# A change to a kernel

A Trainium2 kernel in raw Bass. Each change is traced through the code before it is run; then its result is given, and at the end why.

## The inputs

From the reference program:

~~~python
kernel_name = 'mk_adj_ffn_d2_adj_r2_b4b8c9'
~~~

The reference program's inputs, by name, type and shape:

~~~text
x: float32 [4096, 256]
adj: float32 [4096, 4096]
L0_gnn_W: float32 [256, 256]
L0_gnn_b: float32 [256]
L0_ffn_Wg: float32 [256, 8]
L0_ffn_bg: float32 [8]
L0_ffn_W1: float32 [8, 256, 1024]
L0_ffn_b1: float32 [8, 1024]
L0_ffn_W2: float32 [8, 1024, 256]
L0_ffn_b2: float32 [8, 256]
L1_gnn_W: float32 [256, 256]
L1_gnn_b: float32 [256]
~~~

## The kernel

This version passes the check below. Parts that the changes do not touch are left out, as marked.

~~~python
import concourse.bass as bass
from concourse import mybir
P = 128
T = 4096
NT = T // P
D = 256
DC = D // P
F = 1024
FC = F // P
E = 8
G = 8
NG = NT // G
SWEEP = 1024
NS = T // SWEEP
# ... lines 15 to 21 left out
SLOT = 256
SR = SLOT // P
MAX_SLOTS = (2 * T + E * (SLOT - 1)) // SLOT
MAX_PAIRS = (MAX_SLOTS + 1) // 2
BLOCKS = 2 * MAX_PAIRS * SR
WS = 64.0
# ... lines 28 to 30 left out
F16 = mybir.dt.float16
I32 = mybir.dt.int32
I16 = mybir.dt.int16
ALU = mybir.AluOpType
ACT = mybir.ActivationFunctionType
AX = mybir.AxisListType.X
ds = bass.ds
UNITS = 2 * E * DC
W2_UNIT0 = E * DC
# ... lines 40 to 46 stand in the diff
FLAG = 1.875
SUM_SCALE = 0.25
SUM2_SCALE = 1.0 / 512
W0C = D + 2 + E
class Steps:
    def __init__(self, eng, sem, base=0):
        self.eng, self.sem, self.base, self.n = eng, sem, base, 0
# ... lines 54 to 58 left out
    def link(self, ins):
        self.did(ins)
        self.wait()
def program(nc, x, adjT, W0, b0, Wg, bg, W1, b1t, W2, b2, WL, bL, identity, upper, out):
    ln_rows = nc.dram_tensor("ln_rows", [T + P, ROW], F32, kind="Internal").ap()
    x_rows = nc.dram_tensor("x_rows", [T + P, D], F32, kind="Internal").ap()
# ... lines 65 to 67 left out
    W_AT = X_AT + NT * D * 4 - UNITS * 2 * 1024 * 2
    size = {F32: 4, F16: 2, I32: 4, I16: 2}
    class Region:
        def __init__(self, at, top):
            self.at, self.top = at, top
        def __call__(self, name, shape, dt):
# ... lines 74 to 78 left out
            assert self.at <= self.top, (name, self.at, self.top)
# ... lines 80 to 82 left out
    ident16 = keep("ident16", [P, P], F16)
    before = keep("before", [P, P], F32)
    ones = keep("ones", [P, P], F32)
    before16 = keep("before16", [P, P], F16)
    ones16 = keep("ones16", [P, P], F16)
    zeros16 = keep("zeros16", [P, P], F16)
    bL_all = keep("bL_all", [P, D], F32)
    bg_all = keep("bg_all", [P, E], F32)
    w0s = keep("w0s", [P, 2, DC, W0C], F16)
    wLs = keep("wLs", [P, 2, DC, D], F16)
# ... lines 93 to 95 left out
    val_i = keep("val_i", [P, NT], I32)
    val = keep("val", [P, NT], F32)
    count_i = keep("count_i", [P, P], I32)
    count16 = keep("count16", [P, P], F16)
    spare_i = keep("spare_i", [P, 1], I32)
    spare = keep("spare", [P, 1], F32)
    slots_i = keep("slots_i", [P, 2 * MAX_PAIRS], I32)
    dg = keep("dg", [P, NT], F32)
    r1 = keep("r1", [P, NT], F32)
    b1_sb = keep("b1_sb", [P, E * FC], F32)
# ... lines 106 to 116 left out
    tokens = keep("tokens", [P, BLOCKS + 4 * SR], I32)
    gates = keep("gates", [P, BLOCKS], F32)
    shift1 = gates[:, 0:NT]
    table = keep("table", [P, 64], I32)
# ... lines 121 to 134 left out
    experts = Region(W_AT, end)("experts", [P, UNITS, 2, 1024], F16)
# ... lines 136 to 140 left out
    def w1_part(half, h):
        return w1_flat[:, ds(half * 2 + h, 1), :].rearrange("p a f -> p (a f)")
# ... lines 143 to 147 left out
    pb = [nc.alloc_psum_tensor(f"bank{i}", [P, 512], F32) for i in range(8)]
    sems = {}
    def sem(name):
        if name not in sems:
            sems[name] = nc.alloc_semaphore(name)
        return sems[name]
# ... lines 154 to 160 left out
    def project(pe, dst, hi, lo, cols, w, width):
        k = 0
        for c in range(DC):
            for left, right in ((hi, 0), (lo, 0), (hi, 1)):
                last = pe.matmul(dst, left[:, c, cols], w[:, right, c, 0:width], start=(k == 0), stop=(k == 3 * DC - 1))
# ... lines 166 to 210 left out
    end_at = w("end_at", [P, E], F32)
# ... lines 212 to 220 left out
    past = pb[6][:, P:P + 2 * MAX_PAIRS * E].rearrange("p (s e) -> p s e", e=E)
# ... lines 222 to 229 left out
    place_i = [pb[7][:, (at := next(small)):at + NT].bitcast(I32) for k in range(2)]
    blk_i = [pb[7][:, (at := next(small)):at + NT].bitcast(I32) for k in range(2)]
    need_i = pb[7][:, (at := next(small)):at + E].bitcast(I32)
    need = pb[7][:, (at := next(small)):at + E]
    slots_f = pb[7][:, (at := next(small)):at + 2 * MAX_PAIRS]
# ... lines 235 to 241 left out
    consts = [(before[:, :], upper),
              (bL_all[:, :], bL.rearrange("(a n) -> a n", a=1).partition_broadcast(P)),
              (bg_all[:, :], bg.rearrange("(a n) -> a n", a=1).partition_broadcast(P)),
              (b1_sb[:, :], b1t)]
# ... lines 246 to 254 left out
    for s, at in ((0, range(5, 30, 8)), (1, range(4, 30, 5)), (2, range(4, 30, 5))):
        for j in at:
            UNIT_AT[s, j] = len(UNIT_AT)
    assert len(UNIT_AT) == W2_UNIT0 and NS == 4 and RING == G
# ... lines 259 to 262 left out
    def middle_stage(u):
        return stage[(u - W2_UNIT0) % MIDDLE_RING]
    def place(n):
        return rows_early[:, n % 4, :] if n < NT // 2 else rows_late[:, n - NT // 2, :]
    def out_row(n, first_tile, tiles, table):
        return table[n * P:(n + tiles) * P, :].rearrange("(n p) d -> p n d", p=P)
    def over_tiles(ap):
# ... lines 270 to 286 stand in the diff
        @block.sync
        def _(sp):
            def load_unit(u):
                sp.wait_ge(sem("unit_lo"), u + 1)
                sp.dma_start(unit_f[u % 2][:, :], W1_unit[u]).then_inc(sem(f"unit_loaded{u % 2}"), 16)
            for s in range(NS):
                for j in range(NT):
# ... lines 294 to 296 left out
                    if (s, j) == (0, 3):
                        for dst, src in weights:
                            sp.dma_start(dst, src).then_inc(sem("weights_loaded"), 16)
                    if (s, j) in UNIT_AT:
                        load_unit(UNIT_AT[s, j])
                if s == 0:
                    for dst, src in consts:
                        sp.dma_start(dst, src).then_inc(sem("consts_loaded"), 16)
            def store_x1(g):
                sp.wait_ge(sem("x1_ready"), (g + 1) * G)
                sp.dma_start(x_rows[g * G * P:(g + 1) * G * P, :].rearrange("(n p) d -> p n d", p=P), agg[:, g * G:(g + 1) * G, :]
                             ).then_inc(sem("x1_stored"), 16)
            def store_rows(g):
                sp.wait_ge(sem("rows_lo_ready"), (g + 1) * G)
                k = g * G - NT // 2
                sp.dma_start(ln_rows[g * G * P:(g + 1) * G * P, 0:D].rearrange("(n p) d -> p n d", p=P), rows_late[:, k:k + G, :].bitcast(F32)
                             ).then_inc(sem("late_stored"), 16)
            def load_middle_unit(u):
                k = u - W2_UNIT0
# ... lines 316 to 319 left out
            for k in range(4):
                sp.wait_ge(sem("adj_used"), 3 * NT + 29 + k + RING)
                sp.wait_ge(sem("deg_ready"), 3 * NT + 29 + k + RING)
                load_middle_unit(W2_UNIT0 + k)
            for g in range(2):
                store_x1(g)
            for k in range(4, 6):
                load_middle_unit(W2_UNIT0 + k)
            store_x1(2)
            for k in range(6, 8):
                load_middle_unit(W2_UNIT0 + k)
            store_rows(2)
            store_x1(3)
            for k in range(8, 10):
                load_middle_unit(W2_UNIT0 + k)
# ... lines 335 to 337 left out
            for k in range(UNITS - LATE_UNIT0):
                sp.dma_start(late_stage[k][:, :].rearrange("p (f d) -> p f d", d=D), W2_u[LATE_UNIT0 - W2_UNIT0 + k]
                             ).then_inc(sem("late_loaded"), 16)
            for u in range(W2_UNIT0 + 10, LATE_UNIT0):
                load_middle_unit(u)
            sp.wait_ge(sem("mix_ready"), 1)
            sp.dma_start(ln_rows[0:T, D:ROW].rearrange("(n p) d -> p n d", p=P), mix[:, :, :]
# ... lines 345 to 349 left out
        def _(pool):
# ... lines 351 to 357 left out
            pool.iota(val_i[:, 0:NT // 2], [[P, NT // 2]], base=-T // 2, channel_multiplier=1).then_inc(sem("numbers_set"), 1)
# ... lines 359 to 361 left out
            pool.iota(spare_i[:, :], [[1, 1]], base=T // 2, channel_multiplier=1).then_inc(sem("numbers_set"), 1)
            pool.iota(slots_i[:, :], [[SLOT, 2 * MAX_PAIRS]], base=0, channel_multiplier=0).then_inc(sem("numbers_set"), 1)
# ... lines 364 to 367 left out
            pool.sem_inc(sem("hid_lo_ready"), 2)
# ... lines 369 to 376 left out
            pool.dma_start(ln_rows[T:, :], zrow[:, :]).then_inc(sem("spare_zeroed"), 16)
            pool.dma_start(x_rows[T:, :], zrow[:, 0:D]).then_inc(sem("spare_zeroed"), 16)
# ... lines 379 to 384 left out
            def low_row(n):
                pool.wait_ge(sem("rows_hi_ready"), n + 1)
                pool.tensor_tensor(place(n)[:, D:2 * D], xn8[:, n % G, :], place(n)[:, 0:D], ALU.subtract
                                   ).then_inc(sem("rows_lo_ready"), 1)
            def store_pair(n):
                pool.wait_ge(sem("rows_lo_ready"), n + 2)
                pool.dma_start(ln_rows[n * P:(n + 2) * P, 0:D].rearrange("(n p) d -> p n d", p=P), rows_early[:, n % 4:n % 4 + 2, :].bitcast(F32)
                               ).then_inc(sem(f"early_stored{n // 2 % 2}"), 16)
            pool.wait_ge(sem("unit_lo"), W2_UNIT0 + 2)
# ... lines 394 to 403 left out
            def split_middle(u):
                pool.wait_ge(sem("middle_hi"), 2 * (u - W2_UNIT0) + 2)
                pool.tensor_tensor(experts[:, u, 1, :], middle_stage(u)[:, :], experts[:, u, 0, :], ALU.subtract
                                   ).then_inc(sem("middle_lo"), 1)
            for k in range(4):
                split_middle(W2_UNIT0 + k)
            for n in range(2 * G, 3 * G):
                low_row(n)
            for k in range(4, 6):
                split_middle(W2_UNIT0 + k)
            for n in range(3 * G, NT):
                low_row(n)
            for u in range(W2_UNIT0 + 6, LATE_UNIT0):
# ... lines 417 to 420 left out
            pool.wait_ge(sem("x1_stored"), 16 * NG)
            pool.indirect_dma_start(warm_row[:, :], None, x[:, :], bass.IndirectOffsetOnAxis(ap=spare_i[:, 0:1], axis=0)
                                    ).then_inc(sem("warmed"), 16)
            pool.wait_ge(sem("mix_stored"), 16)
# ... lines 425 to 431 stand in the diff
            v.sem_inc(sem("unit_lo"), 2)
            v.sem_inc(sem("agg_taken"), 4)
            st = Steps(v, sem("v_norm0"))
            var, r, t1, t2, root = norm0
# ... lines 436 to 455 left out
            def rows(g):
                at, tiles = PIECES[g]
                for n in range(at, at + tiles):
                    if n >= XN_RING:
                        v.wait_ge(sem("hid_lo_ready"), n + 1 + 2 - XN_RING)
                    v.tensor_scalar(xn_ring[:, n % XN_RING, :], agg[:, n, :], mv0[:, n, 0:1], r[:, n:n + 1], ALU.subtract, ALU.mult
                                    ).then_inc(sem("xn_ready"), 1)
            def split_unit(u):
                v.wait_ge(sem("unit_hi"), u + 1)
                v.scalar_tensor_tensor(out=unit_out(u, 1), in0=unit_in(u % 2), scalar=WS, in1=unit_out(u, 0),
                                       op0=ALU.mult, op1=ALU.subtract).then_inc(sem("unit_lo"), 1)
            def low_sums(s):
                for k in range(4):
                    ib, c = k // DC, k % DC
                    v.wait_ge(sem("sum_hi_ready"), s * 4 + k + 1)
                    v.scalar_tensor_tensor(out=sum_lo[:, c, ib * HALF_SWEEP:(ib + 1) * HALF_SWEEP], in0=mine(s)[k][:, :],
                                           scalar=SUM_SCALE, in1=sum_hi[:, c, ib * HALF_SWEEP:(ib + 1) * HALF_SWEEP],
                                           op0=ALU.mult, op1=ALU.subtract).then_inc(sem("sum_lo_ready"), 1)
            def take_rows(n):
                bank = other(n // OT + 1)[n % OT % 4]
                v.wait_ge(sem("agg_ps_ready"), n + 1)
                v.tensor_copy(tail[:, n, :], bank[:, D:W0C])
                v.tensor_copy(agg[:, n, :], bank[:, 0:D]).then_inc(sem("agg_taken"), 1)
            def centre_weights():
                v.wait_ge(sem("weights_loaded"), 16 * len(weights))
                v.tensor_tensor(w_f[:, 0, :, :], w_f[:, 0, :, :], w0_end[:, :].unsqueeze(1).broadcast_to([P, DC, D]), ALU.subtract
                                ).then_inc(sem("w0_centred"), 1)
                v.tensor_copy(ident16[:, :], ident[:, :]).then_inc(sem("ident16_ready"), 1)
                v.tensor_tensor(wgx[:, :, :], wg_sb[:, :, :], wg_end[:, :].unsqueeze(1).broadcast_to([P, DC, E]), ALU.subtract
                                ).then_inc(sem("wgx_ready"), 1)
                v.wait_ge(sem("wgx_ready"), 1)
                v.tensor_scalar(wgx16[:, :, 0, :], wgx[:, :, :], WS, None, ALU.mult).then_inc(sem("wgx_ready"), 1)
                v.wait_ge(sem("wgx_ready"), 2)
                v.scalar_tensor_tensor(out=wgx16[:, :, 1, :], in0=wgx[:, :, :], scalar=WS, in1=wgx16[:, :, 0, :],
                                       op0=ALU.mult, op1=ALU.subtract).then_inc(sem("wgx_ready"), 1)
# ... lines 491 to 493 left out
            def split_w0():
                for k, ws in enumerate((w0s, wLs)):
                    v.wait_ge(sem("w_hi_ready"), k + 1)
                    v.scalar_tensor_tensor(out=ws[:, 1, :, 0:D], in0=w_f[:, k, :, :], scalar=WS, in1=ws[:, 0, :, 0:D],
                                           op0=ALU.mult, op1=ALU.subtract).then_inc(sem("w_lo_ready"), 1)
# ... lines 499 to 501 left out
            def split_w0g():
                v.wait_ge(sem("w0g_ps_ready"), 1)
                w0g = pb[7][:, 0:DC * E].rearrange("p (c e) -> p c e", c=DC)
                v.tensor_scalar(w0s[:, 0, :, D + 2:W0C], w0g, WS, None, ALU.mult).then_inc(sem("w0g_ready"), 1)
                v.wait_ge(sem("w0g_ready"), 1)
                v.scalar_tensor_tensor(out=w0s[:, 1, :, D + 2:W0C], in0=w0g, scalar=WS, in1=w0s[:, 0, :, D + 2:W0C],
                                       op0=ALU.mult, op1=ALU.subtract).then_inc(sem("w0g_ready"), 1)
# ... lines 509 to 522 left out
            def take_numbers():
                v.wait_ge(sem("numbers_set"), 6)
                v.wait_ge(sem("consts_loaded"), 16 * len(consts))
                for dst, src in ((val, val_i), (count16, count_i), (spare, spare_i), (before16, before)):
                    v.tensor_copy(dst[:, :], src[:, :]).then_inc(sem("numbers_taken"), 1)
# ... lines 528 to 656 left out
            v.tensor_tensor(gap[:, :], gap_top, best[0][:, :], ALU.subtract).then_inc(sem("gap_ready"), 1)
# ... lines 658 to 667 left out
            st.link(v.tensor_scalar(need_i, running[:, NT, :], float(SLOT - 1), None, ALU.add))
            st.link(v.tensor_single_scalar(need_i, need_i, -SLOT, ALU.bitwise_and))
            st.link(v.tensor_copy(need, need_i))
            st.link(v.tensor_tensor_scan(end_at[:, :], one[:, 0:E], need, 0.0, ALU.mult, ALU.add))
            st.link(v.tensor_tensor(base[:, :], end_at[:, :], need, ALU.subtract))
# ... lines 673 to 679 left out
            for k in range(2):
                st.did(v.tensor_single_scalar(blk_i[k], place_i[k], P.bit_length() - 1, ALU.arith_shift_right))
# ... lines 682 to 716 left out
            st.did(v.scalar_tensor_tensor(out=tokens[:, 0:BLOCKS], in0=found, scalar=float(T // 2), in1=lack,
                                          op0=ALU.add, op1=ALU.add))
            st.did(v.tensor_scalar(tokens[:, BLOCKS:BLOCKS + 4 * SR], spare[:, 0:1].broadcast_to([P, 4 * SR]), float(T // 2), None, ALU.add))
            st.wait()
            v.sem_inc(sem("tokens_ready"), 1)
            st.link(v.tensor_copy(slots_f, slots_i[:, :]))
            st.link(v.tensor_tensor(past, slots_f.unsqueeze(2).broadcast_to([P, 2 * MAX_PAIRS, E]),
# ... lines 724 to 732 stand in the diff
                a.dma_start(agg[:, at:at + tiles, :], x_v[:, at:at + tiles, :]).then_inc(sem(f"x_loaded{g}"), 16)
            a.sem_inc(sem("deg_ready"), RING)
            def row_roots(g):
                at, tiles = PIECES[g]
# ... lines 737 to 742 left out
            def add_degree(s, j):
# ... lines 744 to 747 left out
                if (s, j) in UNIT_AT:
                    u = UNIT_AT[s, j]
                    a.wait_ge(sem(f"unit_loaded{u % 2}"), u // 2 * 16 + 16)
                    a.mul(unit_out(u, 0), unit_in(u % 2), WS).then_inc(sem("unit_hi"), 1)
            def high_sums(s):
# ... lines 753 to 755 left out
                for k in range(4):
                    ib, c = k // DC, k % DC
                    a.activation(sum_hi[:, c, ib * HALF_SWEEP:(ib + 1) * HALF_SWEEP], mine(s)[k][:, :], ACT.Copy,
                                 scale=SUM_SCALE).then_inc(sem("sum_hi_ready"), 1)
# ... lines 760 to 762 left out
            def normalise(n):
                a.wait_ge(sem("shift_ready"), n // G)
                a.wait_ge(sem("rows_lo_ready"), n - G + 1)
                a.activation(xn8[:, n % G, :], agg[:, n, :], ACT.Identity, bias=shift1[:, n:n + 1], scale=r1[:, n:n + 1]
# ... lines 767 to 784 left out
            for j in range(NT):
                next_high_rows(min(NT, 4 + j * 4 // 3), min(NT, 4 + (j + 1) * 4 // 3))
                add_degree(0, j)
                if j == 23:
                    a.wait_ge(sem("b0_loaded"), 16)
                    for k, ws in enumerate((w0s, wLs)):
                        a.mul(ws[:, 0, :, 0:D], w_f[:, k, :, :], WS).then_inc(sem("w_hi_ready"), 1)
# ... lines 792 to 806 left out
            def high_middle(u):
# ... lines 808 to 811 left out
                a.mul(experts[:, u, 0, :], middle_stage(u)[:, :], WS).then_inc(sem("middle_hi"), 1)
                a.mul(middle_stage(u)[:, :], middle_stage(u)[:, :], WS).then_inc(sem("middle_hi"), 1)
# ... lines 814 to 836 left out
            a.wait_ge(sem("middle_lo"), LATE_UNIT0 - W2_UNIT0)
            a.wait_ge(sem("late_loaded"), 16 * (UNITS - LATE_UNIT0))
            for k in range(UNITS - LATE_UNIT0):
                a.mul(experts[:, LATE_UNIT0 + k, 0, :], late_stage[k][:, :], WS).then_inc(sem("late_hi"), 1)
        @block.tensor
        def _(pe):
            pe.sem_inc(sem("adj_used"), RING)
            def tile_sums(s, j):
# ... lines 845 to 847 left out
                for h in range(2):
                    for c in range(DC):
                        for ib in range(IB):
                            last = pe.matmul(mine(s)[ib * DC + c][:, :], feat0[:, j, h, c * P:(c + 1) * P],
                                             adj_0[j % RING][:, ib * HALF_SWEEP:(ib + 1) * HALF_SWEEP],
                                             start=(j == 0 and h == 0), stop=(j == NT - 1 and h == 1))
                last.then_inc(sem("adj_used"), 1)
# ... lines 855 to 857 left out
            def transpose_row(n):
# ... lines 859 to 861 left out
                dst = pb[4 + n % 2][:, 0:D].bitcast(F16).rearrange("p (h c n) -> p h c n", h=2, c=DC)
                for h in range(2):
                    for c in range(DC):
                        last = pe.transpose(dst[:, h, c, :], feat0[:, n, h, c * P:(c + 1) * P], ident16[:, :])
                last.then_inc(sem("xT_ps_ready"), 1)
            def gate_row(n):
                pe.wait_ge(sem("xT_ready"), n + 1)
                k = 0
                for c in range(DC):
                    for h, width in ((0, 2 * E), (1, E)):
                        last = pe.matmul(pb[6][:, n * 2 * E:n * 2 * E + width], xT[n % 2][:, h, c, :],
# ... lines 873 to 875 left out
                last.then_inc(sem("xT_used"), 1)
            def weight_work(j):
                if j == 10:
                    pe.wait_ge(sem("weights_loaded"), 16 * len(weights))
                    for c in range(DC):
                        last = pe.matmul(pb[7][:, 0:E], ones[:, :], wg_sb[:, c, :], start=(c == 0), stop=(c == DC - 1))
                    last.then_inc(sem("wg_sum_ready"), 1)
                if j == 21:
                    pe.wait_ge(sem("b0_loaded"), 16)
                    pe.wait_ge(sem("wgc_ready"), 1)
                    for kc in range(DC):
                        for c in range(DC):
                            last = pe.transpose(pb[7][:, kc * D + c * P:kc * D + (c + 1) * P], w_f[:, 0, c, kc * P:(kc + 1) * P], ident[:, :])
                    last.then_inc(sem("w0T_ps_ready"), 1)
                if j == 30:
                    pe.wait_ge(sem("w0T_ready"), 1)
                    for c in range(DC):
                        for kc in range(DC):
                            last = pe.matmul(pb[7][:, c * E:(c + 1) * E], w0T[:, kc, c * P:(c + 1) * P], wgc[:, kc, :],
                                             start=(kc == 0), stop=(kc == DC - 1))
                    last.then_inc(sem("w0g_ps_ready"), 1)
# ... lines 897 to 943 left out
            for q in range(2 * NT):
                if q % HOTS == 0:
                    pe.wait_ge(sem("hot_ready"), q // HOTS * 2 + 2)
                i, m = q // HOTS % 2, q % HOTS
                pe.matmul(pb[2][:, 0:BLOCKS], row_hot[i][:, m, :], blk_hot[i][:, m, :], start=(q == 0), stop=(q == 2 * NT - 1)
# ... lines 949 to 962 stand in the diff
    with nc.Block() as block:
        @block.sync
        def _(sp):
            sp.dma_start(b2_all[:, :, :].rearrange("p e n -> p (e n)"), b2.rearrange("(a e) n -> a (e n)", a=1).partition_broadcast(P)
                         ).then_inc(sem("b2_loaded"), 16)
            sp.wait_ge(sem("w2_parts"), UNITS - W2_UNIT0)
            for j in range(EARLY):
# ... lines 970 to 1151 stand in the diff
                st.link(v.tensor_scalar(cnt[:, :], tail[:, :, 0], 1.0 / (FLAG * SUM_SCALE), 1.0, ALU.mult, ALU.add))
                v.tensor_scalar(root_in[:, :], cnt[:, :], 1e-30, None, ALU.max).then_inc(sem("cnt_ready"), 1)
            def count_roots():
                v.wait_ge(sem("cnt_root"), 1)
                st.link(v.reciprocal(dinv[:, :], root[:, :]))
# ... lines 1157 to 1160 left out
                st.link(v.scalar_tensor_tensor(out=dinv[:, :], in0=cnt[:, :], scalar=0.0, in1=root[:, :],
                                               op0=ALU.is_gt, op1=ALU.mult))
                st.did(v.tensor_scalar(dinv_y[:, :], dinv[:, :], 1.0 / (YS * FLAG * SUM2_SCALE * WS), None, ALU.mult))
                st.did(v.tensor_scalar(grow[:, :], ident[:, :], 254.0, 1.0, ALU.mult, ALU.add))
                st.link(v.tensor_copy(step16[:, :], step16_i[:, :]))
# ... lines 1166 to 1191 stand in the diff
    agg_lo = w("agg_lo", [P, DC, SWEEP], F16)
    w = Region(W_AT, X_AT)
    adj_g = adj_early + [w(f"adj_g{b}", [P, SWEEP], F32) for b in range(EARLY, RING2)]
    adj_1 = [flags_of(adj_g[b][:, :]) for b in range(RING2)]
    scale = w("scale", [P, G], F32)
    scaled = w("scaled", [P, 2, D], F32)
# ... lines 1198 to 1206 left out
    idx_i = w("idx_i", [P, G, 3], I32)
    val = w("val", [P, G], F32)
    val_i = w("val_i", [P, G], I32)
    sh_i = w("sh_i", [P, 2, G], I32)
# ... lines 1211 to 1214 left out
    res_i = w("res_i", [P, G], I32)
    nib_i = w("nib_i", [P, G, 2], I32)
# ... lines 1217 to 1219 left out
    x2_v = x_rows[0:T, :].rearrange("(n p) d -> p n d", p=P)
    MARK, OP_SHL, OP_SHR, ALU_LO, OUTPUT_LO = 0, 39, 40, 64, 128
    assert ALU_LO + 48 == LOOKED
    GROUPS = ((0, 8), (8, 8), (16, 8), (24, 4), (28, 4))
    LAST_GROUP = len(GROUPS) - 1
    assert sum(tiles for _, tiles in GROUPS) == NT
# ... lines 1226 to 1239 left out
    with nc.Block() as block:
# ... lines 1241 to 1264 left out
        def _(pool):
# ... lines 1266 to 1276 left out
            pool.sem_inc(sem("feat_ready"), 2)
# ... lines 1278 to 1291 left out
        def _(v):
            v.sem_inc(sem("proj_ready"), 4)
            v.sem_inc(sem("x3_ready"), 2)
# ... lines 1295 to 1308 left out
            def low_sums(s):
                for k in range(halves(s) * DC):
                    ib, c = k // DC, k % DC
                    v.wait_ge(sem("agg_hi_ready"), sums_before(s) + k + 1)
                    v.scalar_tensor_tensor(out=agg_lo[:, c, ib * HALF_SWEEP:(ib + 1) * HALF_SWEEP], in0=mine(s)[k][:, :],
                                           scalar=SUM2_SCALE, in1=agg_hi[:, c, ib * HALF_SWEEP:(ib + 1) * HALF_SWEEP],
                                           op0=ALU.mult, op1=ALU.subtract).then_inc(sem("agg_lo_ready"), 1)
# ... lines 1316 to 1374 left out
            for g, (at, tiles) in enumerate(PIECES):
# ... lines 1376 to 1383 left out
                for k in range(tiles):
                    v.wait_ge(sem("feat_ready"), at + k + 1)
                    v.tensor_scalar(scaled[:, (at + k) % 2, :], x_sb[:, at + k, :], mv[:, k, 0:1], scale[:, k:k + 1],
                                    ALU.subtract, ALU.mult).then_inc(sem("scaled_ready"), 1)
# ... lines 1388 to 1400 left out
        def _(a):
            def high_sums(s):
# ... lines 1403 to 1405 left out
                for k in range(halves(s) * DC):
                    ib, c = k // DC, k % DC
                    a.activation(agg_hi[:, c, ib * HALF_SWEEP:(ib + 1) * HALF_SWEEP], mine(s)[k][:, :], ACT.Copy,
                                 scale=SUM2_SCALE).then_inc(sem("agg_hi_ready"), 1)
# ... lines 1410 to 1417 left out
            for g, (at, tiles) in enumerate(PIECES):
                norm_root(a, "n2_", g)
                for n in range(at, at + tiles):
                    a.wait_ge(sem("scaled_ready"), n + 1)
                    a.copy(feat[:, n, 0, :], scaled[:, n % 2, :]).then_inc(sem("feat_hi_ready"), 1)
# ... lines 1423 to 1427 left out
        def _(pe):
            pe.sem_inc(sem("adj_g_used"), RING2)
            def tile_sums(s, j):
# ... lines 1431 to 1436 left out
                for h in range(2):
                    for c in range(DC):
                        for ib in range(halves(s)):
                            last = pe.matmul(mine(s)[ib * DC + c][:, :], feat[:, j, h, c * P:(c + 1) * P],
                                             adj_1[b][:, ib * HALF_SWEEP:(ib + 1) * HALF_SWEEP],
                                             start=(j == 0 and h == 0), stop=(j == NT - 1 and h == 1))
                last.then_inc(sem("adj_g_used"), 1)
# ... lines 1444 to 1484 left out
~~~

## The check

Each version is built for the chip and then run in the instruction-level simulator with its race detector on. The run must end, and the outputs must be finite and agree with the reference within bounds. A version can fail by a data race, a semaphore race, a deadlock, NaN or inf, wrong values, a read of memory that it has not written, or a refusal by the build. The simulator fills memory that was never written with NaN and refuses most reads of bytes that still belong to an earlier tile.

## Change 1, to the kernel above

~~~diff
--- before.py
+++ after.py
@@ -40,7 +40,7 @@
 LATE_UNIT0 = 28
 LATE_ROWS_UNIT = 24
 MIDDLE_RING = 4
-MORE_PAIRS = 2 * MAX_PAIRS
+LAST_SLOT = 2 * MAX_PAIRS
 ROW = D + E
 HOTS = 4
 XN_RING = 8
@@ -270,17 +270,17 @@
         return ap.unsqueeze(1).broadcast_to([P, NT, E])
     def over_experts(ap):
         return ap.unsqueeze(2).broadcast_to([P, NT, E])
-    AHEAD = 4
+    AHEAD = 3
     w = Region(WORK_AT, LATE_AT)
-    rows = [w(f"rows{i}", [P, SR, ROW], F32) for i in range(2)]
+    rows = w("rows", [P, SR, ROW], F32)
     rows_end = w.at
     warm_row = Region(WORK_AT + 8192, LATE_AT)("warm_row", [P, D], F32)
     first_tokens = keep("first_tokens", [P, AHEAD * SR], I32)
-    def gather(pool, i, indices, at):
+    def gather(pool, indices, at):
         for r in range(SR):
-            pool.indirect_dma_start(rows[i][:, r, :], None, ln_rows[:, :],
+            pool.indirect_dma_start(rows[:, r, :], None, ln_rows[:, :],
                                     bass.IndirectOffsetOnAxis(ap=indices[:, at + r:at + r + 1], axis=0)
-                                    ).then_inc(sem(f"rows_loaded{i}"), 16)
+                                    ).then_inc(sem("rows_loaded"), 16)
     XT_FROM, XT_EACH, ROWS_OUT_AT, ROWS_OUT_LAST = 20, 3, 4, 20
     PIECES = ((0, 2), (2, 6), (8, 8), (16, 8), (24, 8))
     with nc.Block() as block:
@@ -425,7 +425,7 @@
             pool.wait_ge(sem("tokens_ready"), 1)
             pool.tensor_copy(first_tokens[:, :], tokens[:, 0:AHEAD * SR]).then_inc(sem("token_ready"), 1)
             pool.wait_ge(sem("token_ready"), 1)
-            gather(pool, 0, first_tokens, 0)
+            gather(pool, first_tokens, 0)
             pool.wait_ge(sem("warmed"), 16)
         @block.vector
         def _(v):
@@ -724,9 +724,9 @@
                                     end_at[:, :].unsqueeze(1).broadcast_to([P, 2 * MAX_PAIRS, E]), ALU.is_ge))
             st.link(v.tensor_reduce(slots_f, past, AX, ALU.add))
             st.did(v.tensor_scalar(table[:, 0:2 * MAX_PAIRS], slots_f, float(E - 1), None, ALU.min))
-            st.link(v.tensor_scalar(table[:, MORE_PAIRS:MORE_PAIRS + 1], end_at[:, E - 1:E], -1.0, None, ALU.add))
-            st.link(v.tensor_single_scalar(table[:, MORE_PAIRS:MORE_PAIRS + 1], table[:, MORE_PAIRS:MORE_PAIRS + 1],
-                                           SLOT.bit_length(), ALU.arith_shift_right))
+            st.link(v.tensor_scalar(table[:, LAST_SLOT:LAST_SLOT + 1], end_at[:, E - 1:E], -1.0, None, ALU.add))
+            st.link(v.tensor_single_scalar(table[:, LAST_SLOT:LAST_SLOT + 1], table[:, LAST_SLOT:LAST_SLOT + 1],
+                                           SLOT.bit_length() - 1, ALU.arith_shift_right))
         @block.scalar
         def _(a):
             for g, (at, tiles) in enumerate(PIECES):
@@ -949,14 +949,13 @@
                           ).then_inc(sem("inverse_used"), 1)
     w = Region(WORK_AT, LATE_AT)
     w.at = rows_end
-    row_gates = [rows[i][:, :, D:ROW] for i in range(2)]
     warm = w("warm", [P, G], F32)
-    rT = [w(f"rT{i}", [P, 2, DC, SLOT], F16) for i in range(2)]
+    rT = w("rT", [P, 2, DC, SLOT], F16)
     act_f = [w(f"act_f{i}", [P, 2, SLOT], F32) for i in range(4)]
-    act_h = [w(f"act_h{i}", [P, 2, FC, SLOT], F16) for i in range(2)]
-    y = [w(f"y{i}", [P, SR, D], F32) for i in range(2)]
+    act_h = w("act_h", [P, 2, FC, SLOT], F16)
+    y = w("y", [P, SR, D], F32)
     FQ = FC // 2
-    token = [w(f"token{i}", [P, (AHEAD + 1) * SR], I32) for i in range(2)]
+    token = w("token", [P, (AHEAD + 1) * SR], I32)
     y_f = w("y_f", [P, SR, D], F32)
     b2_all = w("b2_all", [P, E, D], F32)
     UH = 1024 // D
@@ -970,182 +969,166 @@
                 sp.dma_start(adj_early[j][:, :], adj_v[j, :, 0:SWEEP]).then_inc(sem(f"adj_g_full{j}"), 16)
         @block.gpsimd
         def _(pool):
-            pool.sem_inc(sem("y_free"), 2)
-            def add_rows(i, r):
-                pool.indirect_dma_start(x_rows[:, :], bass.IndirectOffsetOnAxis(ap=token[i][:, r:r + 1], axis=0),
-                                        y[i][:, r, :], None, compute_op=ALU.add).then_inc(sem("landed"), 16)
+            pool.sem_inc(sem("y_free"), 1)
+            def add_rows(r):
+                pool.indirect_dma_start(x_rows[:, :], bass.IndirectOffsetOnAxis(ap=token[:, r:r + 1], axis=0),
+                                        y[:, r, :], None, compute_op=ALU.add).then_inc(sem("landed"), 16)
             def landed_until(s, r):
                 pool.wait_ge(sem("landed"), (s * SR + r) * 16 + 16)
                 pool.sem_inc(sem("waited"), 1)
-            def take_tokens(s, i):
-                pool.tensor_copy(token[i][:, :], tokens[:, ds(s * SR, (AHEAD + 1) * SR)]).then_inc(sem("token_ready"), 1)
+            def rows_free(s):
+                pool.wait_ge(sem("rT_ps_ready"), s + 1)
+                pool.wait_ge(sem("gates_taken"), s + 1)
+                pool.sem_inc(sem("waited"), 1)
+            def take_tokens(s):
+                pool.tensor_copy(token[:, :], tokens[:, ds(s * SR, (AHEAD + 1) * SR)]).then_inc(sem("token_ready"), 1)
                 pool.wait_ge(sem("token_ready"), s + 1 + 1)
             def scaled(s):
-                pool.wait_ge(sem("y_scaled"), (s + 2) * SR)
+                pool.wait_ge(sem("y_scaled"), s * SR + SR)
                 pool.sem_inc(sem("waited"), 1)
-            assert SR == 2 and AHEAD == 4
-            gather(pool, 1, first_tokens, SR)
-            more = pool.value_load(table[0:1, MORE_PAIRS:MORE_PAIRS + 1], min_val=T // SLOT - 1, max_val=MAX_PAIRS - 1)
-            for i in range(2):
-                pool.wait_ge(sem(f"rows_loaded{i}"), 16 * SR)
-                pool.wait_ge(sem("rT_ps_ready"), i + 1 + 1)
-                pool.wait_ge(sem("gates_taken"), i + 1)
-                gather(pool, i, first_tokens, (2 + i) * SR)
-            take_tokens(0, 0)
-            with pool.Fori(0, more) as pr:
-                for k in range(2):
-                    s = pr * 2 + k
-                    scaled(s)
-                    add_rows(k, 0)
-                    pool.wait_ge(sem("rT_ps_ready"), s + 2 + 1 + 1)
-                    pool.wait_ge(sem("gates_taken"), s + 2 + 1)
-                    pool.sem_inc(sem("waited"), 1)
-                    gather(pool, k, token[k], AHEAD * SR)
-                    landed_until(s, 0)
-                    add_rows(k, 1)
-                    pool.wait_ge(sem(f"rows_loaded{1 - k}"), (pr + (k + 2)) * (16 * SR))
-                    take_tokens(s + 1, 1 - k)
-                    landed_until(s, 1)
-                    pool.sem_inc(sem("y_free"), 1)
-            for k in range(2):
-                s = more * 2 + k
+            assert SR == 2 and AHEAD == 3
+            last = pool.value_load(table[0:1, LAST_SLOT:LAST_SLOT + 1], min_val=2 * T // SLOT - 1, max_val=MAX_SLOTS - 1)
+            for s in range(2):
+                pool.wait_ge(sem("rows_loaded"), (s + 1) * 16 * SR)
+                rows_free(s)
+                gather(pool, first_tokens, (s + 1) * SR)
+            take_tokens(0)
+            with pool.Fori(0, last) as s:
                 scaled(s)
-                add_rows(k, 0)
+                add_rows(0)
+                rows_free(s + 2)
+                gather(pool, token, AHEAD * SR)
                 landed_until(s, 0)
-                add_rows(k, 1)
-                if k == 0:
-                    pool.wait_ge(sem("rows_loaded1"), more * (16 * SR) + 2 * 16 * SR)
-                    take_tokens(s + 1, 1)
+                add_rows(1)
+                pool.wait_ge(sem("rows_loaded"), (s + 4) * (16 * SR))
                 landed_until(s, 1)
-            pool.wait_ge(sem("rows_loaded0"), more * (16 * SR) + 2 * 16 * SR)
+                pool.sem_inc(sem("y_free"), 1)
+                take_tokens(s + 1)
+            scaled(last)
+            for r in range(SR):
+                add_rows(r)
+                landed_until(last, r)
             pool.sem_inc(sem("slots_done"), 1)
         @block.tensor
         def _(pe):
-            pe.sem_inc(sem("rT_ps_ready"), 1)
-            pe.sem_inc(sem("y_ps_ready"), 2)
-            more = pe.value_load(table[0:1, MORE_PAIRS:MORE_PAIRS + 1], min_val=T // SLOT - 1, max_val=MAX_PAIRS - 1)
-            def transposes(i):
-                dst = pb[i][:, :].bitcast(F16).rearrange("p (h c n) -> p h c n", h=2, c=DC)
+            last_slot = pe.value_load(table[0:1, LAST_SLOT:LAST_SLOT + 1], min_val=2 * T // SLOT - 1, max_val=MAX_SLOTS - 1)
+            def transposes(s):
+                pe.wait_ge(sem("rows_loaded"), (s + 1) * (16 * SR))
+                dst = pb[0][:, :].bitcast(F16).rearrange("p (h c n) -> p h c n", h=2, c=DC)
                 for h in range(2):
                     for c in range(DC):
                         for r in range(SR):
                             last = pe.transpose(dst[:, h, c, r * P:(r + 1) * P],
-                                                rows[i][:, r, 0:D].bitcast(F16)[:, h * D + c * P:h * D + (c + 1) * P], ident16[:, :])
+                                                rows[:, r, 0:D].bitcast(F16)[:, h * D + c * P:h * D + (c + 1) * P], ident16[:, :])
                 last.then_inc(sem("rT_ps_ready"), 1)
             def expert_of(s):
                 return pe.value_load(table[0:1, ds(s, 1)], min_val=0, max_val=E - 1)
-            def first_layer(s, i, meanwhile=None):
-                e = expert_of(s)
-                pe.wait_ge(sem("rT_ready"), s + 1 + 1)
-                for q in range(FQ):
-                    if q == 2 and meanwhile is not None:
-                        meanwhile()
-                    pe.wait_ge(sem("act_f_ready"), s * FQ + q + 1)
-                    for k in range(2):
-                        f = 2 * q + k
-                        m = 0
-                        for c in range(DC):
-                            for wh, xh in ((0, 0), (0, 1), (1, 0)):
-                                last = pe.matmul(pb[2 + q][:, k * SLOT:(k + 1) * SLOT],
-                                                 w1_part(e * DC + (f // FQ * W2_UNIT0 + c), wh)[:, (f % FQ) * P:(f % FQ + 1) * P],
-                                                 rT[i][:, xh, c, :], start=(m == 0), stop=(m == 5))
-                                m += 1
-                    last.then_inc(sem("act_ps_ready"), 1)
-            def next_transposes(s, i, loads):
-                pe.wait_ge(sem(f"rows_loaded{i}"), loads * (16 * SR))
-                pe.wait_ge(sem("rT_ready"), s)
-                transposes(i)
-            def second_layer(s, i):
-                e = expert_of(s)
-                pe.wait_ge(sem("y_taken"), s + 1 + 1)
+            def first_layer(s, e, q):
+                pe.wait_ge(sem("act_f_ready"), s * FQ + q + 1)
+                for k in range(2):
+                    f = 2 * q + k
+                    m = 0
+                    for c in range(DC):
+                        for wh, xh in ((0, 0), (0, 1), (1, 0)):
+                            last = pe.matmul(pb[2 + q][:, k * SLOT:(k + 1) * SLOT],
+                                             w1_part(e * DC + (f // FQ * W2_UNIT0 + c), wh)[:, (f % FQ) * P:(f % FQ + 1) * P],
+                                             rT[:, xh, c, :], start=(m == 0), stop=(m == 5))
+                            m += 1
+                last.then_inc(sem("act_ps_ready"), 1)
+            def second_layer(s, e, q):
+                pe.wait_ge(sem("act_h_ready"), s * FQ + q + 1)
+                for k in range(2):
+                    f = 2 * q + k
+                    for ah, wh in ((0, 0), (0, 1), (1, 0)):
+                        for r in range(SR):
+                            last = pe.matmul(pb[6 + r][:, 0:D], act_h[:, ah, f, r * P:(r + 1) * P],
+                                             experts[:, ds(e * DC + (W2_UNIT0 + f // UH), 1), wh,
+                                                     (f % UH) * D:(f % UH + 1) * D].rearrange("p a n -> p (a n)"),
+                                             start=(f == 0 and (ah, wh) == (0, 0)), stop=(f == FC - 1 and ah == 1))
+                last.then_inc(sem("act_h_used"), 1)
+            def second_layer_may_begin(s, e):
+                pe.wait_ge(sem("y_taken"), s + 1)
                 pe.wait_ge(sem("w2_parts"), e * 2 + 2)
-                for q in range(FQ):
-                    pe.wait_ge(sem("act_h_ready"), s * FQ + q + 1 + FQ)
-                    for k in range(2):
-                        f = 2 * q + k
-                        for ah, wh in ((0, 0), (0, 1), (1, 0)):
-                            for r in range(SR):
-                                last = pe.matmul(pb[6 + r][:, 0:D], act_h[i][:, ah, f, r * P:(r + 1) * P],
-                                                 experts[:, ds(e * DC + (W2_UNIT0 + f // UH), 1), wh,
-                                                         (f % UH) * D:(f % UH + 1) * D].rearrange("p a n -> p (a n)"),
-                                                 start=(f == 0 and (ah, wh) == (0, 0)), stop=(f == FC - 1 and ah == 1))
-                last.then_inc(sem("y_ps_ready"), 1)
-            pe.wait_ge(sem("rows_loaded0"), 16 * SR)
+            pe.sem_inc(sem("act_h_used"), FQ)
             transposes(0)
-            first_layer(0, 0, lambda: next_transposes(1, 1, 1))
-            with pe.Fori(0, more) as pr:
-                first_layer(pr * 2 + 1, 1)
-                next_transposes(pr * 2 + 2, 0, pr + 2)
-                second_layer(pr * 2, 0)
-                first_layer(pr * 2 + 2, 0)
-                next_transposes(pr * 2 + 3, 1, pr + 2)
-                second_layer(pr * 2 + 1, 1)
-            first_layer(more * 2 + 1, 1)
-            second_layer(more * 2, 0)
-            second_layer(more * 2 + 1, 1)
+            e = expert_of(0)
+            pe.wait_ge(sem("rT_ready"), 1)
+            for q in range(FQ):
+                first_layer(0, e, q)
+            transposes(1)
+            with pe.Fori(0, last_slot) as s:
+                e = expert_of(s + 1)
+                e2 = expert_of(s)
+                pe.wait_ge(sem("rT_ready"), s + 2)
+                first_layer(s + 1, e, 0)
+                second_layer_may_begin(s, e2)
+                second_layer(s, e2, 0)
+                first_layer(s + 1, e, 1)
+                second_layer(s, e2, 1)
+                first_layer(s + 1, e, 2)
+                first_layer(s + 1, e, 3)
+                transposes(s + 2)
+                second_layer(s, e2, 2)
+                second_layer(s, e2, 3)
+            e2 = expert_of(last_slot)
+            second_layer_may_begin(last_slot, e2)
+            for q in range(FQ):
+                second_layer(last_slot, e2, q)
         @block.scalar
         def _(a):
             a.sem_inc(sem("act_f_ready"), FQ)
             a.wait_ge(sem("cnt_ready"), 1)
             a.activation(root[:, :], root_in[:, :], ACT.Sqrt).then_inc(sem("cnt_root"), 1)
             a.activation(warm[:, :], std[:, :], ACT.Gelu)
-            more = a.value_load(table[0:1, MORE_PAIRS:MORE_PAIRS + 1], min_val=T // SLOT - 1, max_val=MAX_PAIRS - 1)
-            with a.Fori(0, more + 1) as pr:
-                for i in range(2):
-                    s = pr * 2 + i
-                    e = a.value_load(table[0:1, ds(s, 1)], min_val=0, max_val=E - 1)
-                    for q in range(FQ):
-                        a.wait_ge(sem("act_ps_ready"), s * FQ + q + 1)
-                        a.wait_ge(sem("act_h_ready"), s * FQ + q + 1)
-                        for k in range(2):
-                            last = a.activation(act_f[q][:, k, :], pb[2 + q][:, k * SLOT:(k + 1) * SLOT], ACT.Gelu,
-                                                bias=b1_sb[:, ds(e * FC + (2 * q + k), 1)], scale=1.0 / WS)
-                        last.then_inc(sem("act_f_ready"), 1)
+            last_slot = a.value_load(table[0:1, LAST_SLOT:LAST_SLOT + 1], min_val=2 * T // SLOT - 1, max_val=MAX_SLOTS - 1)
+            with a.Fori(0, last_slot + 1) as s:
+                e = a.value_load(table[0:1, ds(s, 1)], min_val=0, max_val=E - 1)
+                for q in range(FQ):
+                    a.wait_ge(sem("act_ps_ready"), s * FQ + q + 1)
+                    a.wait_ge(sem("act_f_free"), s * FQ + q + 1)
+                    for k in range(2):
+                        last = a.activation(act_f[q][:, k, :], pb[2 + q][:, k * SLOT:(k + 1) * SLOT], ACT.Gelu,
+                                            bias=b1_sb[:, ds(e * FC + (2 * q + k), 1)], scale=1.0 / WS)
+                    last.then_inc(sem("act_f_ready"), 1)
             a.activation(root_warm[:, :], std[:, 0:1], ACT.Sqrt)
         @block.vector
         def _(v):
-            v.sem_inc(sem("rT_ready"), 1)
-            v.sem_inc(sem("act_h_ready"), FQ)
-            v.sem_inc(sem("y_taken"), 2)
-            v.sem_inc(sem("y_scaled"), SR)
-            more = v.value_load(table[0:1, MORE_PAIRS:MORE_PAIRS + 1], min_val=T // SLOT - 1, max_val=MAX_PAIRS - 1)
-            def take_rows(i):
-                v.tensor_copy(rT[i][:, :, :, :].rearrange("p h c n -> p (h c n)"), pb[i][:, :].bitcast(F16)
-                              ).then_inc(sem("rT_ready"), 1)
-            def split_hidden(s, i, parts=range(FQ)):
-                v.wait_ge(sem("y_ps_ready"), s + 1)
-                for q in parts:
-                    v.wait_ge(sem("act_f_ready"), s * FQ + q + 1 + FQ)
-                    hi = act_h[i][:, 0, 2 * q:2 * q + 2, :]
-                    v.tensor_copy(hi, act_f[q][:, :, :]).then_inc(sem("act_hi_ready"), 1)
-                    v.wait_ge(sem("act_hi_ready"), s * FQ + q + 1)
-                    v.tensor_tensor(act_h[i][:, 1, 2 * q:2 * q + 2, :], act_f[q][:, :, :], hi, ALU.subtract
-                                    ).then_inc(sem("act_h_ready"), 1)
-            def next_rows(s, i):
+            v.sem_inc(sem("act_f_free"), FQ)
+            v.sem_inc(sem("y_taken"), 1)
+            def split_hidden(s, q):
+                v.wait_ge(sem("act_f_ready"), s * FQ + q + 1 + FQ)
+                v.wait_ge(sem("act_h_used"), s * FQ + q + 1)
+                hi = act_h[:, 0, 2 * q:2 * q + 2, :]
+                v.tensor_copy(hi, act_f[q][:, :, :]).then_inc(sem("act_hi_ready"), 1)
+                v.wait_ge(sem("act_hi_ready"), s * FQ + q + 1)
+                v.tensor_tensor(act_h[:, 1, 2 * q:2 * q + 2, :], act_f[q][:, :, :], hi, ALU.subtract
+                                ).then_inc(sem("act_h_ready"), 1)
+                v.sem_inc(sem("act_f_free"), 1)
+            def next_rows(s):
                 e = v.value_load(table[0:1, ds(s, 1)], min_val=0, max_val=E - 1)
-                v.wait_ge(sem("rT_ps_ready"), s + 1 + 1)
-                take_rows(i)
-                v.tensor_copy(gates[:, ds(s * SR, SR)], row_gates[i][:, :, ds(e, 1)].rearrange("p r a -> p (r a)")
+                v.wait_ge(sem("rT_ps_ready"), s + 1)
+                v.tensor_copy(rT[:, :, :, :].rearrange("p h c n -> p (h c n)"), pb[0][:, :].bitcast(F16)).then_inc(sem("rT_ready"), 1)
+                v.tensor_copy(gates[:, ds(s * SR, SR)], rows[:, :, ds(D + e, 1)].rearrange("p r a -> p (r a)")
                               ).then_inc(sem("gates_taken"), 1)
             def split_late(k):
                 v.wait_ge(sem("late_hi"), k + 1)
                 v.scalar_tensor_tensor(out=experts[:, LATE_UNIT0 + k, 1, :], in0=late_stage[k][:, :], scalar=WS,
                                        in1=experts[:, LATE_UNIT0 + k, 0, :], op0=ALU.mult, op1=ALU.subtract
                                        ).then_inc(sem("w2_parts"), 1)
-            def take_y(s, i):
+            def take_y(s):
                 e = v.value_load(table[0:1, ds(s, 1)], min_val=0, max_val=E - 1)
-                v.wait_ge(sem("y_ps_ready"), s + 1 + 2)
-                v.wait_ge(sem("y_scaled"), s * SR + SR)
-                v.wait_ge(sem("gates_taken"), s + 1)
+                v.wait_ge(sem("act_h_used"), (s + 2) * FQ)
                 for r in range(SR):
                     last = v.scalar_tensor_tensor(out=y_f[:, r, :], in0=pb[6 + r][:, 0:D], scalar=1.0 / WS,
                                                   in1=b2_all[:, ds(e, 1), :].rearrange("p a d -> p (a d)"),
                                                   op0=ALU.mult, op1=ALU.add)
                 last.then_inc(sem("y_taken"), 1)
-                v.wait_ge(sem("y_taken"), s + 1 + 2)
+            def scale_y(s):
+                v.wait_ge(sem("y_taken"), s + 2)
+                v.wait_ge(sem("gates_taken"), s + 1)
                 v.wait_ge(sem("y_free"), s + 1)
                 for r in range(SR):
-                    v.tensor_scalar(y[i][:, r, :], y_f[:, r, :], gates[:, ds(s * SR + r, 1)], None, ALU.mult
+                    v.tensor_scalar(y[:, r, :], y_f[:, r, :], gates[:, ds(s * SR + r, 1)], None, ALU.mult
                                     ).then_inc(sem("y_scaled"), 1)
             st = Steps(v, sem("v_root"))
             def count_inputs():
@@ -1166,26 +1149,29 @@
                 for k in range(3):
                     st.did(v.tensor_scalar(rank[:, k * 16:(k + 1) * 16], step16[:, :], -1.0, 16.0, ALU.mult, ALU.add))
             v.sem_inc(sem("w2_parts"), LATE_UNIT0 - W2_UNIT0)
+            last_slot = v.value_load(table[0:1, LAST_SLOT:LAST_SLOT + 1], min_val=2 * T // SLOT - 1, max_val=MAX_SLOTS - 1)
             count_inputs()
-            next_rows(0, 0)
+            next_rows(0)
             count_roots()
             for k in range(2):
                 split_late(k)
-            split_hidden(0, 0, range(0, 1))
-            next_rows(1, 1)
-            split_hidden(0, 0, range(1, FQ))
+            for q in range(FQ - 1):
+                split_hidden(0, q)
+            next_rows(1)
+            split_hidden(0, FQ - 1)
             for k in range(2, UNITS - LATE_UNIT0):
                 split_late(k)
             v.wait_ge(sem("b2_loaded"), 16)
-            with v.Fori(0, more) as pr:
-                for k in range(2):
-                    s = pr * 2 + (k + 1)
-                    split_hidden(s, (k + 1) % 2)
-                    next_rows(s + 1, k)
-                    take_y(s - 1, k)
-            split_hidden(more * 2 + 1, 1)
-            take_y(more * 2, 0)
-            take_y(more * 2 + 1, 1)
+            with v.Fori(0, last_slot) as s:
+                split_hidden(s + 1, 0)
+                split_hidden(s + 1, 1)
+                next_rows(s + 2)
+                split_hidden(s + 1, 2)
+                take_y(s)
+                split_hidden(s + 1, 3)
+                scale_y(s)
+            take_y(last_slot)
+            scale_y(last_slot)
     w = Region(WORK_AT, LATE_AT)
     feat = w("feat", [P, NT, 2, D], F16)
     agg_hi = w("agg_hi", [P, DC, SWEEP], F16)
~~~

### Trace

1. Hunks in order.
   - Constants: `MORE_PAIRS` becomes `LAST_SLOT`, still column 40 of `table`.
   - `AHEAD` goes from 4 to 3, `rows` becomes one buffer, and `rows_loaded{i}` becomes `rows_loaded`.
   - The pool's first gather drops its index, and the table entry is shifted by 8 instead of 9.
   - `rT`, `act_h`, `y` and `token` become single buffers, and `rT`'s transposes use only `pb[0]`.
   - The pool, PE, ACT and DVE loops run per slot. New semaphores are `act_h_used` and `act_f_free`. `y_ps_ready` goes, as do several initial increments.

2. Constants. MAX_SLOTS = (8192 + 2040) // 256 = 39, MAX_PAIRS = 20, BLOCKS = 80. `table` has 64 columns, so column 40 is free. `SLOT.bit_length() - 1` is 8, so the entry is (end − 1) >> 8, between 31 and 38. This matches `min_val=2 * T // SLOT - 1` and `max_val=MAX_SLOTS - 1`.

3. Bounds at last = 38.
   - `take_tokens(s + 1)` in the last trip reads tokens 76..83. `tokens` has 80 + 8 = 88 columns.
   - `next_rows(s + 2)` there is slot 39: `table` column 39, `gates` columns 78 and 79 of 80.
   - `ds(D + e, 1)` reaches at most 263 of ROW = 264. All of these lie inside.

4. Space. Every changed buffer shrinks or keeps its size, and `rows` sits where `rows[0]` sat. `warm_row` stays at WORK_AT + 8192. There is no growth to sum.

5. Gather chain. The first block gathers slot 0 from `first_tokens` columns 0-1, and the prologue gathers slots 1 and 2 from columns 2..5 of 6. Trip s gathers slot s+3 from `token` columns 6-7, and `token` holds slots s..s+3. Is `rows` overwritten while in use? `rows_free(s)` waits `rT_ps_ready` >= s+1 and `gates_taken` >= s+1, which are the two readers of slot s. That closes it.

6. One semaphore with several DMAs: can `rows_loaded` be met by the wrong increments? Each wait asks for the whole sum: 32, 64, then `(s + 4) * (16 * SR)`. The next gather is issued only after that sum and the transposes of that slot. The DMA page's warning about two transfers sharing a semaphore does not bite here, because both transfers of a slot are demanded in full.

7. Deadlock, prologue. PE transposes slot 0 and DVE's `next_rows(0)` raises `rT_ready` to 1. `first_layer(0, e, q)` needs `act_f_ready` 1..4, met by the initial 4. DVE splits q = 0..2 with `act_h_used` needs 1..3, also met by the initial 4. PE's `transposes(1)` needs 64, from the gather after `rows_free(0)`. `next_rows(1)` follows, then split (0,3).

8. Deadlock, trip s. PE's `first_layer(s+1, e, 0)` needs GELU (s,0). `second_layer(s, e2, 0)` needs split (s,0), done one trip earlier. DVE's split (s+1,0) needs `act_h_used` 4s+5, which is 4 initial plus `second_layer(s,0)`. `next_rows(s+2)` needs `transposes(s+2)`, whose rows come from pool trip s−1. That trip needs only `scale_y(s-1)` and `next_rows(s+1)`, both in DVE trip s−1. Split (s+1,2), `take_y(s)` and split (s+1,3) need `second_layer(s,2)` and `(s,3)`, which wait only on splits of slot s. After the loop, `second_layer(last)` needs splits done in the last trip. No cycle exists.

9. Single `rT` and `pb[0]`. `transposes(s+2)` follows `pe.wait_ge(sem("rT_ready"), s + 2)`, so the copy out of `pb[0]` for slot s+1 is done. `next_rows(s+2)` waits on `transposes(s+2)`, queued after `first_layer(s+1, e, 3)`. The Trainium skill's PSUM page says matmuls start and complete in program order, so the old `rT` readers have finished.

10. `act_h`, `pb[6 + r]`, `y`. `split_hidden` waits `act_h_used` before writing. `second_layer_may_begin(s)` waits `y_taken` s+1 before the banks are reused, and `take_y` waits `(s + 2) * FQ`. `scale_y` waits `y_free` s+1, raised after both adds have landed.

11. Removed wait: `take_y` no longer waits `y_scaled` before rewriting `y_f`. In trip s >= 1, `next_rows(s+2)` depends through the gather on `scaled(s-1)`, so the old reads are done. The final `take_y(last)` has no such chain. It is a write after reads on one strict-FIFO engine. The passing code does the same shape on ACT: `a.mul(experts[:, u, 0, :], middle_stage(u)...)` followed directly by a write of `middle_stage(u)`. That is weak ground for a fault.

12. `act_f_free`. Who releases `act_f[q]`? The last reader is the `tensor_tensor` with `in0=act_f[q]`; its completion raises `act_h_ready`. Then comes a bare `v.sem_inc(sem("act_f_free"), 1)` with no wait on `act_h_ready` between. The old ACT loop waited on `act_h_ready`, attached to that reader; the new one waits `act_f_free`. The PSUM page states that sequencer-only semaphore operations wait only for earlier instructions to be dispatched, and that a trailing increment is no completion signal.

13. Does another chain cover ACT's rewrite of `act_f[q]` for slot s+1? For q = 0 and 1, PE waited `rT_ready` s+2, raised by a DVE copy queued after splits (s,0) and (s,1). For q = 2, PE waited `y_taken` s+1, from `take_y(s-1)`, queued after split (s,2); at s = 0, `next_rows(1)` follows that split. With DVE's FIFO those can be argued closed.

14. For q = 3, `first_layer(s+1, e, 3)` is issued after `second_layer(s, e2, 1)`, whose wait is `act_h_ready` 4s+2. The wait for 4s+4 stands in `second_layer(s, e2, 3)`, later in the queue. After split (s,3) DVE has `scale_y(s-1)`, whose effect reaches PE only through `transposes(s+2)`, also later. ACT waits `act_ps_ready` 4s+8 and `act_f_free` 4s+8, the latter being the initial 4 plus 4s+4 bare increments. Concretely at s = 0, GELU (1,3) writes `act_f[3]` while nothing but the bare increment orders the `tensor_tensor` of split (0,3), which reads it. This stays open.

15. The rest of this code waits before each bare non-initial increment: `st.wait()` before `tokens_ready`, and `landed` before `waited` and `y_free`. That agrees with the reading of step 12.

16. Weighing. Counts, bounds and liveness close, and values would come out right on a lucky schedule. The open place is `act_f[3]`: a DVE read against an ACT write with no completion edge, present in every trip and visible to a race detector whatever the timing. The `y_f` reuse ranks far below it. The forecast is a data race on `act_f`, with some doubt about whether the checker counts a bare increment as following the engine's earlier work.

Verdict before the run: it fails with a data race (chance of passing: 27 in 100).

### Result

The version failed with a data race.

~~~text
RaceCondition: Single-core race (core 0)
WRITE(act_f3_4540) without proper synchronization with prior op READ(act_f3_4540) which is DVE instruction #591, but this WRITE is only synchronized with DVE instructions through #590.
Prior Instruction I-5867 : DVE TensorTensor wait:S[act_hi_ready]>=4 out=[dt.float16@act_h_4541_set+3584:[[4096, 128], [1, 512]]] in=[dt.float32@act_f3_4540_set:[[512, 128], [1, 512]], dt.float16@act_h_4541_set+1536:[[4096, 128], [1, 512]]] op=AluOpType.subtract  update:S[act_h_ready]++1
Current Instruction I-5755 : ACT Activation out=[dt.float32@act_f3_4540_set:[[512, 128], [1, 256]]] in=[dt.float32@bank5_set:[[512, 128], [1, 256]], dt.float32@b1_sb_72_set:R[Activation_tmp_5753][[64, 128], [1, 1]], 0.015625, 0] func=ActivationFunctionType.Gelu 
~~~

## Trying a fix

Step 14 found this. I-5867, waiting for `act_hi_ready` 4, is split (0,3)'s `tensor_tensor`, DVE #591, reading `act_f3`; I-5755 is the GELU rewriting it from `bank5`. The bare `act_f_free` increment carries DVE only through #590. It needs a completed-reader wait before it.

~~~diff
--- before.py
+++ after.py
@@ -1104,4 +1104,5 @@
                 v.tensor_tensor(act_h[:, 1, 2 * q:2 * q + 2, :], act_f[q][:, :, :], hi, ALU.subtract
                                 ).then_inc(sem("act_h_ready"), 1)
+                v.wait_ge(sem("act_h_ready"), s * FQ + q + 1)
                 v.sem_inc(sem("act_f_free"), 1)
             def next_rows(s):
~~~

`act_h_ready` now starts at 0, so the count s * FQ + q + 1 is exactly the increment of this split's `tensor_tensor`. The release of `act_f[q]` then follows its last read. Only DVE raises that semaphore, by an instruction already queued, so the wait adds no cycle. The remaining doubt is a race that the first one hid, chiefly the rewrite of `y_f` in the final `take_y`; that is a same-engine write after a read and weighs little. Chance of passing: 90 in 100.

The patched version failed with a data race.

~~~text
RaceCondition: Single-core race (core 0)
WRITE(y_f_4544) without proper synchronization with prior op READ(y_f_4544) which is DVE instruction #1096, but this WRITE is only synchronized with DVE instructions through #1095.
Prior Instruction I-5988 : DVE TensorScalarPtr out=[dt.float32@y_4542_set:[[512, 128], [1, 256]]] in=[dt.float32@y_f_4544_set:[[512, 128], [1, 256]], dt.float32@gates_85_set:R[DVE_tmp_5993][[80, 128], [1, 1]]] op0=AluOpType.mult reverse0=False op1=AluOpType.bypass reverse1=False apply_transpose=False is_tensor_scalar_addr=False is_scalar_tensor_tensor=False is_tensor_tensor_scan=False negate_second_output=False  update:S[y_scaled]++1
[cut]
~~~

### A second try, on top of the first

The first fault is gone: the message no longer names `act_f3`. It now shows one which that fault hid, doubted in step 11. I-5988, DVE #1096, is a `scale_y` multiply reading `y_f` for r = 0 and raising `y_scaled`; a later write of `y_f` is ordered only through #1095. The writer is cut, but the only printed writer is `take_y`. In the loop, `next_rows(s + 2)` reaches back through the gather to `scaled(s - 1)`. The final `take_y(last_slot)` follows `scale_y(last_slot - 1)` with no such link, so it is the likely writer. Change 1 dropped the old `y_scaled` wait. The reads of slots before s leave that count at s * SR, as the initial SR is gone, and `take_y(s)` has to wait for it before writing.

~~~diff
--- before.py
+++ after.py
@@ -1120,4 +1120,5 @@
                 e = v.value_load(table[0:1, ds(s, 1)], min_val=0, max_val=E - 1)
                 v.wait_ge(sem("act_h_used"), (s + 2) * FQ)
+                v.wait_ge(sem("y_scaled"), s * SR)
                 for r in range(SR):
                     last = v.scalar_tensor_tensor(out=y_f[:, r, :], in0=pb[6 + r][:, 0:D], scalar=1.0 / WS,
~~~

Each `scale_y` raises `y_scaled` by two, so before `take_y(s)` the count is 2s, reached by instructions already in DVE's queue. Slot 0 asks for 0 and passes; the last slot asks for `last_slot` * SR, which the loop has supplied. Both reads are then complete before either write. No cycle and no new increment arise. A third hidden race is possible, yet the other single buffers have waits on their readers, so a pass is likely. Chance of passing: 90 in 100.

The patched version passed the check.

The run confirms both waits together; the first try's run shows `act_f3` gone with the first alone, while the second was not run alone. The patched version was not run on a chip. It removes both reported faults and keeps the change's per-slot loops and single buffers. It gives up DVE's passing each `tensor_tensor` before completion; a wait on `act_h_ready` in ACT is another place. The first try's "weighs little" proved wrong.

## Why change 1 failed

The deciding rule is from the Trainium skill's PSUM page: the sequencer waits only for earlier instructions to be dispatched, so a trailing increment is not completion. Before the change ACT waited on `act_h_ready`, attached to the reader itself. By that page a chip can be harmed too; not run.

The second fault is of another kind: the check reported a read and a later write of the same buffer with no completion edge between them, although the printed code has both in one engine's queue. That the write is the final `take_y`'s is inferred from the waits, since the message is cut there. The old `take_y` had one, `y_scaled` >= s * SR + SR with an initial SR. The change removed both the wait and the initial count. Inside the loop the gather chain stood in for it from s = 1 on; after the loop nothing did. Whether a chip would meet this second race, with VectorE's queue strictly in order, the runs do not show.

The trace in hindsight. The forecast was right. Step 12 decided it and step 14 named the buffer and the read of split (0,3), while the slot of the write is inferred; 4s+8 recounts as the initial 4 plus 4s+4.

Step 15 is false in "`landed` before `waited`": that holds in `landed_until` only, while `rows_free` raises `waited` after `rT_ps_ready` and `gates_taken`, and `scaled` after `y_scaled`. Its "each" also reaches over left-out lines.

The first result settles the doubt of step 16: the checker does not take a bare increment as completion of the reader before it. It left step 11's `y_f` reuse open, and the next run reported it. Step 11 had found that the final `take_y(last)` lacks the chain, but called it "weak ground for a fault", and step 16 ranked it "far below". The ACT pair that step 11 cites does stand in the passing code with no wait between its two lines, so the check does not report every such reuse on one engine. The runs do not show why it let that pair through, and the pair was no evidence that it would let `y_f` through.

To carry over. When a change moves a buffer's release from an increment attached to its last reader to a separate `sem_inc` behind that reader, check that a wait on the reader's completion stands between them, or that another chain orders the rewrite for every part `q`. When it drops a wait between a read and a rewrite on one engine, check the calls after the loop too: a chain that covers each trip may not reach them.
